# Reordering the per-step work of the dense phases on the Pool, Scalar and Vector engines (row norms, square sums, residual and LayerNorm chain)

A Trainium2 kernel in raw Bass, reviewed for correctness before it was run.

## The reference

~~~python
import numpy as np
import jax
import jax.numpy as jnp
def _softmax(x, axis=-1):
    return jax.nn.softmax(x, axis=axis)
def _gelu(x):
    return jax.nn.gelu(x, approximate=True)
def _silu(x):
    return jax.nn.silu(x)
def _sigmoid(x):
    return jax.nn.sigmoid(x)
def _layernorm(x, axis=-1, eps=1e-05):
    m = jnp.mean(x, axis=axis, keepdims=True)
    v = jnp.var(x, axis=axis, keepdims=True)
    return (x - m) / jnp.sqrt(v + eps)
def _scatter_add(tgt, idx, src, axis=0):
    return tgt.at[idx].add(src)
def _segment_sum(src, seg, n):
    return jax.ops.segment_sum(src, seg, n)
kernel_name = 'mk_gnn_resnorm_d4_gnn_r64_220398'
def setup_inputs(seed: int=0):
    np.random.seed(seed)
    _w = jnp.asarray
    def _rec_inputs():
        import jax
        import jax.numpy as jnp
        _gk = jax.random.key(seed)
        x = -0.0003713 + 1 * jax.random.normal(jax.random.fold_in(_gk, 1), (50000, 128), jnp.float32)
        _s = jax.random.randint(jax.random.fold_in(_gk, 2), (6250,), 0, 50000, jnp.int32)
        _d = jax.random.randint(jax.random.fold_in(_gk, 3), (6250,), 0, 50000, jnp.int32)
        _loop = jnp.arange(50000, dtype=jnp.int32)
        src = jnp.concatenate([_s, _d, _loop])
        dst = jnp.concatenate([_d, _s, _loop])
        _o = jnp.argsort(dst, stable=True)
        src = src[_o]
        dst = dst[_o]
        return (x, src, dst)
    x, src, dst = _rec_inputs()
    def _L0_gnn_setup():
        import jax, jax.numpy as jnp
        import numpy as np
        N = 100000
        E = 12500
        D = 128
        OUT = 128
        key = jax.random.key(seed)
        k = jax.random.split(key, 6)
        x = jax.random.normal(k[0], (N, D), dtype=jnp.float32)
        edge_index = jax.random.randint(k[1], (2, E), 0, N, dtype=jnp.int64)
        Wl = jax.random.normal(k[2], (D, OUT), dtype=jnp.float32) / np.sqrt(D)
        bl = jax.random.normal(k[3], (OUT,), dtype=jnp.float32) * 0.01
        Wr = jax.random.normal(k[4], (D, OUT), dtype=jnp.float32) / np.sqrt(D)
        br = jax.random.normal(k[5], (OUT,), dtype=jnp.float32) * 0.01
        return {'x': x, 'edge_index': edge_index, 'Wl': Wl, 'bl': bl, 'Wr': Wr, 'br': br}
    _L0_gnn_all = _L0_gnn_setup()
    _L0_gnn_in = {k: v for k, v in _L0_gnn_all.items() if k in ('Wl', 'bl', 'Wr', 'br')}
    del _L0_gnn_all
    def _L1_gnn_setup():
        import jax, jax.numpy as jnp
        import numpy as np
        N_NODES = 50000
        N_EDGES = 9375
        DIM_H = 128
        LN_EPS = 1e-05
        def _layer_norm(x, gamma, beta):
            mu = jnp.mean(x, axis=-1, keepdims=True)
            var = jnp.mean(jnp.square(x - mu), axis=-1, keepdims=True)
            return gamma * (x - mu) * jax.lax.rsqrt(var + LN_EPS) + beta
        key = jax.random.key(seed)
        ks = jax.random.split(key, 8)
        s = 1.0 / np.sqrt(DIM_H)
        return {'nodes': jax.random.normal(ks[0], (N_NODES, DIM_H), jnp.float32), 'W_msg': jax.random.normal(ks[1], (DIM_H, DIM_H), jnp.float32) * s, 'b_msg': jnp.zeros((DIM_H,), jnp.float32), 'w_ih': jax.random.normal(ks[2], (3 * DIM_H, DIM_H), jnp.float32) * s, 'w_hh': jax.random.normal(ks[3], (3 * DIM_H, DIM_H), jnp.float32) * s, 'b_ih': jnp.zeros((3 * DIM_H,), jnp.float32), 'b_hh': jnp.zeros((3 * DIM_H,), jnp.float32), 'ln_gamma': jnp.ones((DIM_H,), jnp.float32), 'ln_beta': jnp.zeros((DIM_H,), jnp.float32), 'edge_src': jax.random.randint(ks[4], (N_EDGES,), 0, N_NODES, jnp.int32), 'edge_dst': jax.random.randint(ks[5], (N_EDGES,), 0, N_NODES, jnp.int32)}
    _L1_gnn_all = _L1_gnn_setup()
    _L1_gnn_in = {k: v for k, v in _L1_gnn_all.items() if k in ('W_msg', 'b_msg', 'w_ih', 'w_hh', 'b_ih', 'b_hh', 'ln_gamma', 'ln_beta')}
    del _L1_gnn_all
    def _L2_gnn_setup():
        import jax, jax.numpy as jnp
        import numpy as np
        N = 50000
        E = 12500
        IN_DIM = 128
        OUT_DIM = 128
        key = jax.random.key(seed)
        k1, k2, k3, k4, k5, k6 = jax.random.split(key, 6)
        x = jax.random.normal(k1, (N, IN_DIM), dtype=jnp.float32)
        edge_index = jax.random.randint(k2, (2, E), 0, N, dtype=jnp.int64)
        bound = 1.0 / np.sqrt(IN_DIM)
        w_self = jax.random.uniform(k3, (OUT_DIM, IN_DIM), minval=-bound, maxval=bound, dtype=jnp.float32)
        b_self = jax.random.uniform(k4, (OUT_DIM,), minval=-bound, maxval=bound, dtype=jnp.float32)
        w_neigh = jax.random.uniform(k5, (OUT_DIM, IN_DIM), minval=-bound, maxval=bound, dtype=jnp.float32)
        b_neigh = jax.random.uniform(k6, (OUT_DIM,), minval=-bound, maxval=bound, dtype=jnp.float32)
        return {'x': x, 'edge_index': edge_index, 'w_self': w_self, 'b_self': b_self, 'w_neigh': w_neigh, 'b_neigh': b_neigh}
    _L2_gnn_all = _L2_gnn_setup()
    _L2_gnn_in = {k: v for k, v in _L2_gnn_all.items() if k in ('w_self', 'b_self', 'w_neigh', 'b_neigh')}
    del _L2_gnn_all
    def _L3_gnn_setup():
        import jax, jax.numpy as jnp
        import numpy as np
        N = 10000
        E = 10000
        D = 128
        EPS = 1e-08
        def _gcn_conv(x, src, dst, deg_isqrt, W, b, n):
            h = x @ W
            norm = deg_isqrt[src] * deg_isqrt[dst]
            msgs = h[src] * norm[:, None]
            out = jax.ops.segment_sum(msgs, dst, num_segments=n)
            return out + b
        def _pairnorm_pn(x):
            norm = jnp.sqrt(jnp.sum(x * x, axis=1, keepdims=True)) + EPS
            return x / norm
        key = jax.random.key(seed)
        ks = jax.random.split(key, 8)
        x = jax.random.normal(ks[0], (N, D), dtype=jnp.float32)
        edge_index = jax.random.randint(ks[1], (2, E), 0, N, dtype=jnp.int64)
        scale = 1.0 / np.sqrt(D)
        W1 = jax.random.normal(ks[2], (D, D), dtype=jnp.float32) * scale
        b1 = jnp.zeros((D,), dtype=jnp.float32)
        W2 = jax.random.normal(ks[3], (D, D), dtype=jnp.float32) * scale
        b2 = jnp.zeros((D,), dtype=jnp.float32)
        W3 = jax.random.normal(ks[4], (D, D), dtype=jnp.float32) * scale
        b3 = jnp.zeros((D,), dtype=jnp.float32)
        return {'x': x, 'edge_index': edge_index, 'W1': W1, 'b1': b1, 'W2': W2, 'b2': b2, 'W3': W3, 'b3': b3}
    _L3_gnn_all = _L3_gnn_setup()
    _L3_gnn_in = {k: v for k, v in _L3_gnn_all.items() if k in ('W1', 'b1', 'W2', 'b2', 'W3', 'b3')}
    del _L3_gnn_all
    return {'x': x, 'src': src, 'dst': dst, 'L0_gnn_Wl': _L0_gnn_in['Wl'], 'L0_gnn_bl': _L0_gnn_in['bl'], 'L0_gnn_Wr': _L0_gnn_in['Wr'], 'L0_gnn_br': _L0_gnn_in['br'], 'L1_gnn_W_msg': _L1_gnn_in['W_msg'], 'L1_gnn_b_msg': _L1_gnn_in['b_msg'], 'L1_gnn_w_ih': _L1_gnn_in['w_ih'], 'L1_gnn_w_hh': _L1_gnn_in['w_hh'], 'L1_gnn_b_ih': _L1_gnn_in['b_ih'], 'L1_gnn_b_hh': _L1_gnn_in['b_hh'], 'L1_gnn_ln_gamma': _L1_gnn_in['ln_gamma'], 'L1_gnn_ln_beta': _L1_gnn_in['ln_beta'], 'L2_gnn_w_self': _L2_gnn_in['w_self'], 'L2_gnn_b_self': _L2_gnn_in['b_self'], 'L2_gnn_w_neigh': _L2_gnn_in['w_neigh'], 'L2_gnn_b_neigh': _L2_gnn_in['b_neigh'], 'L3_gnn_W1': _L3_gnn_in['W1'], 'L3_gnn_b1': _L3_gnn_in['b1'], 'L3_gnn_W2': _L3_gnn_in['W2'], 'L3_gnn_b2': _L3_gnn_in['b2'], 'L3_gnn_W3': _L3_gnn_in['W3'], 'L3_gnn_b3': _L3_gnn_in['b3']}
def reference(x, src, dst, L0_gnn_Wl, L0_gnn_bl, L0_gnn_Wr, L0_gnn_br, L1_gnn_W_msg, L1_gnn_b_msg, L1_gnn_w_ih, L1_gnn_w_hh, L1_gnn_b_ih, L1_gnn_b_hh, L1_gnn_ln_gamma, L1_gnn_ln_beta, L2_gnn_w_self, L2_gnn_b_self, L2_gnn_w_neigh, L2_gnn_b_neigh, L3_gnn_W1, L3_gnn_b1, L3_gnn_W2, L3_gnn_b2, L3_gnn_W3, L3_gnn_b3):
    import jax
    import jax.numpy as jnp
    def _L0_gnn_ref(x, edge_index, Wl, bl, Wr, br):
        import jax, jax.numpy as jnp
        import numpy as np
        N = 100000
        E = 12500
        D = 128
        OUT = 128
        n = x.shape[0]
        tgt = edge_index[0]
        nbr = edge_index[1]
        agg_sum = jax.ops.segment_sum(x[nbr], tgt, num_segments=n)
        deg = jax.ops.segment_sum(jnp.ones((edge_index.shape[1],), x.dtype), tgt, num_segments=n)
        agg = agg_sum / jnp.maximum(deg, 1.0)[:, None]
        out = jax.nn.relu(x @ Wl + bl + agg @ Wr + br)
        norm = jnp.linalg.norm(out, axis=1, keepdims=True) + 1e-06
        return out / norm
    def _L1_gnn_ref(nodes, W_msg, b_msg, w_ih, w_hh, b_ih, b_hh, ln_gamma, ln_beta, edge_src, edge_dst):
        import jax, jax.numpy as jnp
        import numpy as np
        N_NODES = 50000
        N_EDGES = 9375
        DIM_H = 128
        LN_EPS = 1e-05
        def _layer_norm(x, gamma, beta):
            mu = jnp.mean(x, axis=-1, keepdims=True)
            var = jnp.mean(jnp.square(x - mu), axis=-1, keepdims=True)
            return gamma * (x - mu) * jax.lax.rsqrt(var + LN_EPS) + beta
        n_nodes = nodes.shape[0]
        msg_e = nodes[edge_src] @ W_msg.T + b_msg
        messages = jax.ops.segment_sum(msg_e, edge_dst, num_segments=n_nodes)
        msg = messages + jnp.mean(nodes, axis=0)
        gi = msg @ w_ih.T + b_ih
        gh = nodes @ w_hh.T + b_hh
        i_r, i_z, i_n = jnp.split(gi, 3, axis=-1)
        h_r, h_z, h_n = jnp.split(gh, 3, axis=-1)
        r = jax.nn.sigmoid(i_r + h_r)
        z = jax.nn.sigmoid(i_z + h_z)
        n = jnp.tanh(i_n + r * h_n)
        h_next = (1.0 - z) * n + z * nodes
        out = _layer_norm(h_next, ln_gamma, ln_beta)
        out = out + messages
        return out
    def _L2_gnn_ref(x, edge_index, w_self, b_self, w_neigh, b_neigh):
        import jax, jax.numpy as jnp
        import numpy as np
        N = 50000
        E = 12500
        IN_DIM = 128
        OUT_DIM = 128
        src = edge_index[0]
        dst = edge_index[1]
        n = x.shape[0]
        agg = jax.ops.segment_sum(x[src], dst, num_segments=n)
        deg = jax.ops.segment_sum(jnp.ones((src.shape[0],), dtype=x.dtype), dst, num_segments=n)
        deg = jnp.maximum(deg, 1.0)[:, None]
        mean_neigh = agg / deg
        return x @ w_self.T + b_self + mean_neigh @ w_neigh.T + b_neigh
    def _L3_gnn_ref(x, edge_index, W1, b1, W2, b2, W3, b3):
        import jax, jax.numpy as jnp
        import numpy as np
        N = 10000
        E = 10000
        D = 128
        EPS = 1e-08
        def _gcn_conv(x, src, dst, deg_isqrt, W, b, n):
            h = x @ W
            norm = deg_isqrt[src] * deg_isqrt[dst]
            msgs = h[src] * norm[:, None]
            out = jax.ops.segment_sum(msgs, dst, num_segments=n)
            return out + b
        def _pairnorm_pn(x):
            norm = jnp.sqrt(jnp.sum(x * x, axis=1, keepdims=True)) + EPS
            return x / norm
        n = x.shape[0]
        loops = jnp.arange(n, dtype=edge_index.dtype)
        src = jnp.concatenate([edge_index[0], loops])
        dst = jnp.concatenate([edge_index[1], loops])
        deg = jax.ops.segment_sum(jnp.ones_like(dst, dtype=x.dtype), dst, num_segments=n)
        deg_isqrt = jnp.where(deg > 0, jax.lax.rsqrt(jnp.maximum(deg, 1.0)), 0.0)
        prev = x
        for W, b in ((W1, b1), (W2, b2)):
            x = _gcn_conv(x, src, dst, deg_isqrt, W, b, n)
            x = _pairnorm_pn(x)
            x = x + prev
            prev = x
            x = jax.nn.gelu(x, approximate=False)
        return _gcn_conv(x, src, dst, deg_isqrt, W3, b3, n)
    edge_index = jnp.stack([src, dst])
    x = _layernorm(x + _L0_gnn_ref(x, edge_index, L0_gnn_Wl, L0_gnn_bl, L0_gnn_Wr, L0_gnn_br), axis=-1)
    x = _layernorm(x + _L1_gnn_ref(x, L1_gnn_W_msg, L1_gnn_b_msg, L1_gnn_w_ih, L1_gnn_w_hh, L1_gnn_b_ih, L1_gnn_b_hh, L1_gnn_ln_gamma, L1_gnn_ln_beta, src, dst), axis=-1)
    x = _layernorm(x + _L2_gnn_ref(x, edge_index, L2_gnn_w_self, L2_gnn_b_self, L2_gnn_w_neigh, L2_gnn_b_neigh), axis=-1)
    x = _layernorm(x + _L3_gnn_ref(x, edge_index, L3_gnn_W1, L3_gnn_b1, L3_gnn_W2, L3_gnn_b2, L3_gnn_W3, L3_gnn_b3), axis=-1)
    return x
_drawn_inputs = setup_inputs
def setup_inputs(seed=0):
    import zlib
    import numpy as np
    out = dict(_drawn_inputs(seed))
    spreads = {'L1_gnn_b_msg': (0.0, 0.1),
     'L1_gnn_b_ih': (0.0, 0.27),
     'L1_gnn_b_hh': (0.0, 0.402),
     'L1_gnn_ln_gamma': (1.0, 0.2),
     'L1_gnn_ln_beta': (0.0, 0.1),
     'L3_gnn_b1': (0.0, 2.0),
     'L3_gnn_b2': (0.0, 0.8),
     'L3_gnn_b3': (0.0, 0.1)}
    factors = {'L0_gnn_bl': 64.0, 'L0_gnn_br': 64.0}
    for name, (base, spread) in spreads.items():
        noise = np.random.default_rng([zlib.crc32(name.encode()), seed]).standard_normal(out[name].shape)
        drawn = base * np.exp(spread * noise) if base else spread * noise
        out[name] = jnp.asarray(drawn.astype(out[name].dtype))
    for name, factor in factors.items():
        out[name] = (out[name] * factor).astype(out[name].dtype)
    return out
~~~

## The kernel before

This version passed the check below.

Parts that the change does not touch are left out, as marked.

~~~python
from contextlib import ExitStack
import concourse.bass as bass
from concourse import mybir
ALU = mybir.AluOpType
ACT = mybir.ActivationFunctionType
AX = mybir.AxisListType
F32 = mybir.dt.float32
F16 = mybir.dt.float16
BF16 = mybir.dt.bfloat16
I32 = mybir.dt.int32
P = 128
D = 128
N = 50000
E = 62500
A = 4
BLK = P * A
NB = -(-N // BLK)
LAST = N - BLK
SHIFT = ((NB - 1) * BLK - LAST) // A
COLS = NB * A
R = 6
S = 3
EP = 125
EJ = E // EP
C = 4
G2 = 2 * C
PR = 8
MAXR = -(-EJ // (2 * PR))
KP = MAXR * 2 * PR
MAXT = -(-E // (P * G2))
KC = MAXT * G2
TRASH = N
ZROWS = 6
ROWS = 396 * P
BIG = float(1 << 24)
FILL = -2.0 * BIG
HOT = 5
HJ = 25
L0, L1, L2, CV1, CV2, CV3 = range(6)
PHASES = 6
LN_EPS = 1e-5
NORM_EPS = {L0: 1e-6, CV1: 1e-8, CV2: 1e-8}
STAGES = {
# ... lines 44 to 88 left out
STORES = {L0: 2, L1: 2, L2: 2, CV1: 3, CV2: 2, CV3: 1}
NORMED = (L0, L1, L2, CV3)
FINAL = {L0: 6, L1: 9, L2: 5, CV1: 5, CV2: 5, CV3: 5}
DEPTH = 3
def stores_before(ph, slot):
    return 16 * sum(STORES[q] for q in range(ph)) * len(range(slot, NB, R))
def build(nc, x, src, dst, Wl, bl, Wr, br, W_msg, b_msg, w_ih, w_hh, b_ih, b_hh, gamma, beta,
          w_self, b_self, w_neigh, b_neigh, W1, b1, W2, b2, W3, b3, out):
    with ExitStack() as ctx:
        def sb(name, shape, dt=F32):
            return ctx.enter_context(nc.sbuf_tensor(name, shape, dt))
        def sem(name):
            return ctx.enter_context(nc.semaphore(name))
        def table(name, rows):
            return nc.dram_tensor(name, [rows, D], F32, kind="Internal").ap()
        x1, x2, y3, h1, y4, y5 = (table(n, N) for n in ("x1", "x2", "y3", "h1", "y4", "y5"))
        sums = [table("sum_even", ROWS), table("sum_odd", ROWS)]
        lists = nc.dram_tensor("lists", [P * KC + P * KP, 2], I32, kind="Internal").ap()
        OWN = [x, x1, x2, y3, h1, y3]
        SOURCE = [x, x1, x2, y3, y4, y5]
        RESULT = [x1, x2, y3, y4, y5, out]
# ... lines 110 to 125 left out
        BIAS = {L0: bl_, L2: bself_, CV1: bc1_, CV2: bc2_, CV3: bc3_}
# ... lines 127 to 135 left out
        SCALE = {L0: inv_s, L2: inv_d, CV1: dis, CV2: dis, CV3: dis}
        SEED = {L0: own_n, L1: own_n, L2: own_n1, CV1: own_n1, CV2: own_n1}
# ... lines 138 to 143 left out
        ROOMS = 3 * R + 13 * S
# ... lines 145 to 215 left out
        bank = [ctx.enter_context(nc.psum_tensor(f"bank{i}", [P, BLK], F32)) for i in range(8)]
# ... lines 217 to 281 left out
        def _(sp):
# ... lines 283 to 321 left out
            def store_h1(k):
                after(sp, "residual", CV1, k)
                alone(sp)
                sp.dma_start(rows_of(h1, k), res[:, k.s3, :]).then_inc(stored[k.slot], 16)
            def store_result(ph, k):
                if k.last():
# ... lines 328 to 337 left out
            def dense(ph):
# ... lines 339 to 342 left out
                def step(k):
                    if not isinstance(k.b, int) or k.b + 1 < NB:
                        load(ph, k.back(-1))
                    if ph in SEED and k.back(FINAL[ph] + 2).exists():
                        store_seed(ph, k.back(FINAL[ph] + 2))
                    if k.back(FINAL[ph] + 1).exists():
                        store_result(ph, k.back(FINAL[ph] + 1))
                    if ph == CV1 and k.back(FINAL[ph]).exists() and not k.back(FINAL[ph]).last():
                        store_h1(k.back(FINAL[ph]))
                steps(sp, step, FINAL[ph] + DEPTH)
# ... lines 353 to 357 left out
        def _(pool):
# ... lines 359 to 391 left out
            def deal(q, g, first=False):
                if not first:
                    pool.wait_ge(s_dealt[g], q * (16 * PR))
                    alone(pool)
                at_ = bass.ds(q * (2 * PR) + g * PR, PR)
                pool.tensor_copy(deal_now[:, g, :], deal_i[:, at_])
                pool.tensor_copy(pairs_now[:, g, :, :], pairs[:, at_, :]).then_inc(s_deal_staged, 1)
                pool.wait_ge(s_deal_staged, q * 2 + (g + 1))
                alone(pool)
                for j in range(PR):
                    pool.indirect_dma_start(lists, bass.IndirectOffsetOnAxis(ap=deal_now[:, g, j:j + 1], axis=0),
                                            pairs_now[:, g, j, :], None).then_inc(s_dealt[g], 16)
            deal(0, 0, first=True)
# ... lines 405 to 412 left out
            def gather(ph, q, g):
                pool.wait_ge(staged[ph], q * 2 + (g + 1))
                alone(pool)
                if not (isinstance(q, int) and q == 0):
                    pool.wait_ge(summed_eq[ph], q * 2 + (g - 1))
                    alone(pool)
                for c in range(C):
                    pool.indirect_dma_start(rows_in[:, g, c, :], None, SOURCE[ph],
                                            bass.IndirectOffsetOnAxis(ap=idx_now[:, g, c:c + 1], axis=0)
                                            ).then_inc(landed[ph][g], 16)
            def add(ph, q, g, first=False):
# ... lines 424 to 431 left out
                for c in range(C):
                    pool.indirect_dma_start(sums[ph % 2], bass.IndirectOffsetOnAxis(ap=to_now[:, room, c:c + 1], axis=0),
                                            rows_sum[:, room, c, :], None, compute_op=ALU.add).then_inc(added[ph], 16)
            def aggregate(ph):
                if ph == L0:
                    pool.wait_ge(s_zeroed, 32)
                else:
                    for slot in range(R):
                        pool.wait_ge(stored[slot], stores_before(ph, slot))
# ... lines 441 to 448 left out
                add(ph, last_turn, 1)
                pool.wait_ge(added[ph], turns * (32 * C))
                alone(pool)
                pool.memset(pass_mark[:, :], 0.0).then_inc(s_pass_done, 1)
            def power(ph, k, out_, in_, i, needs, gives):
                after(pool, needs, ph, k)
                pool.tensor_tensor(out_[:, k.slot, :], in_[:, k.slot, :], powers[:, i, :], ALU.pow).then_inc(stage[gives], 1)
            def prescale(k):
                after(pool, "own_added", L0, k)
                after(pool, "turned", L0, k.back(S))
                pool.tensor_tensor(v3(scaled[:, k.s3, :]), v3(sm[:, k.s3, :]), cols(SCALE[L0], k),
                                   ALU.mult).then_inc(stage["prescaled"], 1)
            def operand(ph, k):
                after_loads(pool, ph, k)
                after(pool, "residual", ph, k.back(R))
                if ph == L2:
                    pool.tensor_tensor(v3(extra[:, k.slot, :]), v3(own[:, k.slot, :]), each(BIAS[L2]),
                                       ALU.add).then_inc(stage["own_ready"], 1)
                    return
                pool.tensor_tensor(v3(extra[:, k.slot, :]), v3(own[:, k.slot, :]), cols(dis_inv, k),
                                   ALU.mult).then_inc(stage["own_ready"], 1)
            def seeds(ph, k):
                after(pool, "result", ph, k)
                after_stores(pool, ph, k.back(S))
                pool.tensor_tensor(v3(seed[:, k.s3, :]), v3(result[:, k.s3, :]), cols(SEED[ph], k),
                                   ALU.mult).then_inc(stage["seeded"], 1)
            def dense(ph):
                def step(k):
                    j = k.back(FINAL[ph] - 1)
                    if ph in NORMED and j.exists():
                        power(ph, j, rs, ve, 0, "var_eps", "rstd")
                    if k.exists():
                        if ph == L0:
                            prescale(k)
                        if ph in (L2, CV1, CV3):
                            operand(ph, k)
                    if ph in NORM_EPS and k.back(3).exists():
                        power(ph, k.back(3), nrm, ss, 1, "squared", "norm")
                    if ph in SEED and k.back(FINAL[ph] + 1).exists():
                        seeds(ph, k.back(FINAL[ph] + 1))
                steps(pool, step, FINAL[ph] + DEPTH)
            def dense_gru(k):
                if k.back(7).exists():
                    power(L1, k.back(7), rs_1, ve_1, 0, "var_eps1", "rstd1")
                j = k.back(3)
                if j.exists():
                    after_loads(pool, L1, j)
                    after(pool, "message", L1, j)
                    after(pool, "residual", L1, j.back(R))
                    pool.tensor_tensor(extra[:, j.slot, :], own[:, j.slot, :], scaled[:, j.s3, :],
                                       ALU.add).then_inc(stage["own_message"], 1)
                    after(pool, "own_message", L1, j)
                    pool.tensor_tensor(v3(extra[:, j.slot, :]), v3(extra[:, j.slot, :]), each(beta_),
                                       ALU.add).then_inc(stage["own_ready"], 1)
                j = k.back(4)
                if j.exists():
                    after(pool, "candidate", L1, j)
                    after(pool, "update", L1, j)
                    after(pool, "turned_out", L1, j)
                    after(pool, "state_turned", L1, j.back(S))
                    pool.tensor_tensor(kept[:, j.s3, :], own_T[:, j.slot, :], new[:, j.s3, :],
                                       ALU.subtract).then_inc(stage["old_less_new"], 1)
                    after(pool, "old_less_new", L1, j)
                    pool.tensor_tensor(kept[:, j.s3, :], kept[:, j.s3, :], update[:, j.s3, :],
                                       ALU.mult).then_inc(stage["kept"], 1)
                if k.back(8).exists():
                    power(L1, k.back(8), rs, ve, 0, "var_eps", "rstd")
            for ph in range(PHASES):
                aggregate(ph)
                if ph == L0:
                    pool.wait_ge(s_roots, 1)
                if ph == L1:
                    steps(pool, dense_gru, FINAL[ph] + DEPTH)
                else:
                    dense(ph)
        @block.tensor
        def _(pe):
# ... lines 526 to 561 left out
            def sum_equal(ph, q, g, first=False):
                room = g % 2
                pe.wait_ge(matched[ph], q * 2 + (g + 1))
                pe.wait_ge(landed[ph][room], q * (16 * C) + (16 * C if g >= 0 else 0))
                if not first:
                    pe.wait_ge(rows_out[ph], q * 2 + (g - 1))
# ... lines 568 to 572 left out
            def count_keys(ph, q, g, first=False):
                if ph == L0:
                    for c in range(C):
                        key_hist(q * G2 + (g * C + c), c % 2, first=first and c == 0)
            def aggregate(ph):
                keys(ph, 0, 0, first=True)
# ... lines 579 to 596 left out
            def turn(ph, k):
# ... lines 598 to 600 left out
                for a in range(A):
                    if ph in (L0, L2):
                        nc.tensor.transpose(sub(bank[k.two], a), sub(own[:, k.slot, :], a), ident[:, :])
                    last = nc.tensor.transpose(sub(bank[2 + k.two], a), sub(scaled[:, k.s3, :], a), ident[:, :])
                last.then_inc(stage["turned"], 1)
            def multiply(ph, k):
                after(pe, "turned_out", ph, k)
                if ph == L0:
                    after(pe, "relued", ph, k.back(2))
                else:
                    after(pe, "residual", ph, k.back(3 if ph in (CV1, CV2) else 2))
                into = product_bank(ph, k)
                w_sum = {L0: straight[:, 1, :], L2: weights_T[:, 8, :], CV1: straight[:, 2, :], CV2: straight[:, 3, :],
                         CV3: straight[:, 4, :]}[ph]
                w_own = {L0: straight[:, 0, :], L2: weights_T[:, 7, :]}.get(ph)
                for a in range(A):
                    if ph != L2:
                        nc.tensor.matmul(sub(into, a), ident[:, :], rows_bc[:, BIAS[ph], :], start=True, stop=False)
                    if w_own is not None:
                        nc.tensor.matmul(sub(into, a), sub(own_T[:, k.slot, :], a), w_own, start=ph == L2, stop=False)
                    last = nc.tensor.matmul(sub(into, a), sub(gT[:, k.s3, :], a), w_sum, start=False, stop=True)
                last.then_inc(stage["product"], 1)
            def column_sums(k):
                after(pe, "result", L0, k)
                w = inv_n[:, 1:2] if k.last() else inv_n[:, 0:1]
                for a in range(A):
                    last = nc.tensor.matmul(bank[6][:, 0:1], sub(result[:, k.s3, :], a), w,
                                            start=isinstance(k.b, int) and k.b == 0 and a == 0, stop=True,
                                            skip_group_check=True)
                last.then_inc(stage["summed"], 1)
            def dense(ph):
                def step(k):
                    if k.back(1).exists():
                        turn(ph, k.back(1))
                    if k.back(2).exists():
                        multiply(ph, k.back(2))
                    if ph == L0 and k.back(6).exists():
                        column_sums(k.back(6))
                steps(pe, step, FINAL[ph] + DEPTH)
            def dense_gru(k):
# ... lines 641 to 648 left out
                if j.exists():
                    after(pe, "state", L1, j)
                    after(pe, "state_out", L1, j.back(1))
                    ahead = j.back(-3)
                    after(pe, "msg_out", L1, ahead if ahead.exists() else Blk(NB - 1, NB - 1, (NB - 1) // R))
                    for a in range(A):
                        last = nc.tensor.transpose(sub(bank[3], a), sub(kept[:, j.s3, :], a), ident[:, :])
# ... lines 656 to 687 left out
            for ph in range(PHASES):
                aggregate(ph)
                if ph == L1:
# ... lines 691 to 696 left out
                    steps(pe, dense_gru, FINAL[ph] + DEPTH)
                else:
                    dense(ph)
        @block.scalar
        def _(act):
# ... lines 702 to 715 left out
                group(ph, 0, 1, first=True)
                with act.Fori(1, turns) as q:
                    group(ph, q, 0)
                    group(ph, q, 1)
            def turned_out(ph, k):
                after(act, "turned", ph, k)
                if ph in (L0, L2):
                    after(act, "product", ph, k.back(R))
                    nc.scalar.copy(own_T[:, k.slot, :], bank[k.two][:, :])
                after(act, "product", ph, k.back(S))
                nc.scalar.copy(gT[:, k.s3, :], bank[2 + k.two][:, :]).then_inc(stage["turned_out"], 1)
            def prescale(ph, k):
                after_loads(act, ph, k)
                after(act, "turned", ph, k.back(S))
                for a in range(A):
                    last = nc.scalar.activation(sub(scaled[:, k.s3, :], a), sub(sm[:, k.s3, :], a), ACT.Copy,
                                                scale=col(SCALE[ph], k, a))
                last.then_inc(stage["prescaled"], 1)
            def squares(ph, k):
                after(act, "product", ph, k)
                rows = product_bank(ph, k)
                if ph == L0:
                    after(act, "residual", ph, k.back(S))
                    nc.scalar.activation(r[:, k.s3, :], rows[:, :], ACT.Relu).then_inc(stage["relued"], 1)
                    after(act, "relued", ph, k)
                    rows = r[:, k.s3, :]
                for a in range(A):
                    last = nc.scalar.activation(junk_sq[:, k.s3, a, :], sub(rows, a), ACT.Square,
                                                accum_out=ss[:, k.slot, a:a + 1])
                last.then_inc(stage["squared"], 1)
            def gelu(ph, k):
                after(act, "residual", ph, k)
                after(act, "result", ph, k.back(S))
                nc.scalar.activation(r[:, k.s3, :], res[:, k.s3, :], ACT.Gelu).then_inc(stage["gelued"], 1)
            def dense(ph):
                def step(k):
                    if ph in NORM_EPS and k.back(3).exists():
                        squares(ph, k.back(3))
                    if k.back(1).exists():
                        turned_out(ph, k.back(1))
                    if ph in (CV1, CV2) and k.back(4).exists():
                        gelu(ph, k.back(4))
                    if ph in (L2, CV3) and k.exists():
                        prescale(ph, k)
                if ph in (CV1, CV2):
                    nc.scalar.preload_act_table(ACT.Gelu)
                steps(act, step, FINAL[ph] + DEPTH)
            def dense_gru(k):
                if k.exists():
                    after(act, "turned", L1, k)
                    after(act, "gates_zn", L1, k.back(R))
                    after(act, "old_less_new", L1, k.back(R))
                    nc.scalar.copy(own_T[:, k.slot, :], bank[0][:, :])
                    after(act, "product", L1, k.back(S))
                    nc.scalar.copy(gT[:, k.s3, :], bank[1][:, :]).then_inc(stage["turned_out"], 1)
                j = k.back(6)
                if j.exists():
                    after(act, "state_turned", L1, j)
                    after(act, "stats1", L1, j.back(S))
                    after(act, "normed1", L1, j.back(S))
                    nc.scalar.copy(state[:, j.s3, :], bank[3][:, :]).then_inc(stage["state_out"], 1)
                j = k.back(4)
                if j.exists():
                    after(act, "candidate_in", L1, j)
                    after(act, "state", L1, j.back(S))
                    nc.scalar.activation(new[:, j.s3, :], cand[:, j.s3, :], ACT.Tanh, bias=gate_c[:, 2:3]
                                         ).then_inc(stage["candidate"], 1)
                j = k.back(7)
                if j.exists():
                    after(act, "shifted1", L1, j)
                    after(act, "state_out", L1, j)
                    after(act, "result", L1, j.back(S))
                    for a in range(A):
                        last = nc.scalar.activation(sub(res[:, j.s3, :], a), sub(state[:, j.s3, :], a), ACT.Identity,
                                                    bias=nb_1[:, j.slot, a:a + 1], scale=rs_1[:, j.slot, a:a + 1])
                    last.then_inc(stage["normed1"], 1)
                j = k.back(FINAL[L1] + 1)
# ... lines 793 to 814 left out
            for ph in range(PHASES):
# ... lines 816 to 820 left out
                if ph == L1:
                    act.wait_ge(s_gate_c, 1)
                    nc.scalar.preload_act_table(ACT.Sigmoid)
                    steps(act, dense_gru, FINAL[ph] + DEPTH)
                else:
                    dense(ph)
        @block.vector
        def _(dve):
# ... lines 829 to 833 left out
            V = nc.vector
# ... lines 835 to 858 left out
            link(V.tensor_copy(rank, place_i))
            link(V.tensor_scalar(place_f[0:EP, :], rank[0:EP, 0:EJ], 65536.0, -BIG, ALU.mult, ALU.add))
            for i in range(2):
                last = V.tensor_tensor(pack[i][0:EP, :], place_f[0:EP, :], ends_f[i][0:EP, :], ALU.add)
            link(last)
            for i in range(2):
                last = V.tensor_tensor(pack[i][0:EP, :], pack[i][0:EP, :], differ[0:EP, :], ALU.mult)
            link(last)
            link(V.tensor_scalar(place_f[0:EP, :], differ[0:EP, :], -FILL, FILL, ALU.mult, ALU.add))
            for i in range(2):
                last = V.tensor_tensor(pack[i][0:EP, :], pack[i][0:EP, :], place_f[0:EP, :], ALU.add)
# ... lines 870 to 874 left out
            with dve.Fori(0, deals) as q:
                for h in range(2):
# ... lines 877 to 880 left out
                    for i in range(2):
                        V.tensor_copy(packed[i][:, bass.ds(q * (2 * PR) + h * PR, PR)], top8[:, i, :])
                    for i in range(2):
                        last = V.match_replace(pack[i], top8[:, i, :], pack[i], FILL)
# ... lines 885 to 960 left out
            def numbers():
# ... lines 962 to 978 left out
                link(V.reciprocal(dis[:, :], dis_inv[:, :]))
                link(V.tensor_tensor(dis[:, :], dis[:, :], deg_gcn[:, :], ALU.mult))
                link(V.tensor_tensor(dis_inv[:, :], dis_inv[:, :], dis[:, :], ALU.add))
                link(V.tensor_scalar(dis_inv[:, :], dis_inv[:, :], 0.5, None, ALU.mult))
                V.reciprocal(dis[:, :], dis_inv[:, :]).then_inc(s_roots, 1)
            def stage_in(ph, q, g, first=False):
                key = 0 if ph == L0 else 1
                at_ = bass.ds(q * G2 + g * C, C)
                if not first:
                    dve.wait_ge(landed[ph][g], q * (16 * C))
                V.tensor_copy(idx_now[:, g, :], gidx[:, key, at_])
                V.tensor_copy(key_now[:, g, :], key_f[:, key, at_]).then_inc(staged[ph], 1)
            def match(ph, q, g, first=False):
# ... lines 992 to 999 left out
                for c in range(C):
                    n = (c + 1) * P
                    last = V.scalar_tensor_tensor(out=junk[:, c, 0:n], in0=equal[:, room, c, 0:n], scalar=1.0,
                                                  in1=earlier[:, c, 0:n], op0=ALU.mult, op1=ALU.mult,
                                                  accum_out=n_earlier[:, room, c:c + 1])
                last.then_inc(picked[ph], 1)
# ... lines 1006 to 1008 left out
                dve.wait_ge(picked[ph], q * 8 + (4 * g + 2))
                V.tensor_tensor(pick[:, room, 2, :], pick[:, room, 0, :], pick[:, room, 1, :], ALU.mult).then_inc(picked[ph], 1)
                dve.wait_ge(picked[ph], q * 8 + (4 * g + 3))
                V.tensor_tensor(pick[:, room, 0, :], pick[:, room, 2, :], key_now[:, room, :], ALU.add).then_inc(picked[ph], 1)
# ... lines 1013 to 1016 left out
            def aggregate(ph):
# ... lines 1018 to 1036 left out
                if ph == L0:
                    numbers()
            def row_stats(ph, k, rows, bn6, tag=""):
                for a in range(A):
                    last = V.bn_stats(bn6[:, k.slot, a, :], sub(rows, a))
                last.then_inc(stage["stats" + tag], 1)
            def mean_variance(ph, k, bn6, mv, tag=""):
                after(dve, "stats" + tag, ph, k)
                alone(dve)
                for a in range(A):
                    last = V.bn_aggr(mv[:, k.slot, a, :], bn6[:, k.slot, a, :])
                last.then_inc(stage["aggr" + tag], 1)
            def variance_eps(ph, k, mv, ve, tag=""):
                after(dve, "aggr" + tag, ph, k)
                V.tensor_scalar(ve[:, k.slot, :], mv[:, k.slot, :, 1], LN_EPS, None, ALU.add).then_inc(stage["var_eps" + tag], 1)
            def shift(ph, k, mv, rs, nb, tag=""):
                V.scalar_tensor_tensor(out=nb[:, k.slot, :], in0=mv[:, k.slot, :, 0], scalar=-1.0, in1=rs[:, k.slot, :],
                                       op0=ALU.mult, op1=ALU.mult).then_inc(stage["shifted" + tag], 1)
            def norm_eps(ph, k):
                after(dve, "norm", ph, k)
                V.tensor_scalar(nrm_e[:, k.slot, :], nrm[:, k.slot, :], NORM_EPS[ph], None, ALU.add).then_inc(stage["norm_eps"], 1)
            def norm_inv(ph, k):
                after(dve, "norm_eps", ph, k)
                V.reciprocal(nrm_inv[:, k.slot, :], nrm_e[:, k.slot, :]).then_inc(stage["norm_inv"], 1)
            def residual_scaled(ph, k):
                x_ = extra[:, k.slot, :] if ph == CV1 else own[:, k.slot, :]
                after(dve, "norm_inv", ph, k)
                if ph == L0:
                    after(dve, "squared", ph, k)
                    rows = r[:, k.s3, :]
                else:
                    after(dve, "product", ph, k)
                    after(dve, "gelued", ph, k.back(S))
                    rows = product_bank(ph, k)
                if ph == CV1:
                    after(dve, "own_ready", ph, k)
                    after_stores(dve, ph, k.back(S))
                for a in range(A):
                    last = V.scalar_tensor_tensor(out=sub(res[:, k.s3, :], a), in0=sub(rows, a),
                                                  scalar=nrm_inv[:, k.slot, a:a + 1], in1=sub(x_, a),
                                                  op0=ALU.mult, op1=ALU.add)
                last.then_inc(stage["residual"], 1)
            def residual(ph, k):
                after(dve, "product", ph, k)
                after(dve, "own_ready", ph, k)
                V.tensor_tensor(res[:, k.s3, :], product_bank(ph, k)[:, :], extra[:, k.slot, :],
                                ALU.add).then_inc(stage["residual"], 1)
            def finish(ph, k):
                if ph in NORMED:
                    after(dve, "shifted", ph, k)
                else:
                    after(dve, "gelued", ph, k)
                if ph in SEED:
                    after(dve, "seeded", ph, k.back(S))
                if ph == L0:
                    after(dve, "summed", ph, k.back(S))
                after_stores(dve, ph, k.back(S))
                rs_ = (rsd if ph == L2 else rs)[:, k.slot, :]
                for a in range(A):
                    if ph in NORMED:
                        last = V.tensor_scalar(sub(result[:, k.s3, :], a), sub(res[:, k.s3, :], a), rs_[:, a:a + 1],
                                               nb[:, k.slot, a:a + 1], ALU.mult, ALU.add)
                    else:
                        last = V.tensor_scalar(sub(result[:, k.s3, :], a), sub(r[:, k.s3, :], a), col(dis, k, a), None, ALU.mult)
                last.then_inc(stage["result"], 1)
            def own_added(k):
                after_loads(dve, L0, k)
                for a in range(A):
                    last = V.scalar_tensor_tensor(out=sub(sm[:, k.s3, :], a), in0=sub(own[:, k.slot, :], a),
                                                  scalar=col(own_n, k, a), in1=sub(sm[:, k.s3, :], a),
                                                  op0=ALU.mult, op1=ALU.add)
                last.then_inc(stage["own_added"], 1)
            def prescale(ph, k):
                after_loads(dve, ph, k)
                after(dve, "turned", ph, k.back(S))
                for a in range(A):
                    last = V.tensor_scalar(sub(scaled[:, k.s3, :], a), sub(sm[:, k.s3, :], a), col(dis, k, a), None, ALU.mult)
                last.then_inc(stage["prescaled"], 1)
            def dense_normed(ph):
                end = FINAL[ph]
                def step(k):
                    if ph == L0 and k.back(end - 2).exists():
                        norm_eps(ph, k.back(end - 2))
                    if k.back(end - 1).exists():
                        mean_variance(ph, k.back(end - 1), bn6, mv)
                    if ph == L0 and k.back(end - 2).exists():
                        norm_inv(ph, k.back(end - 2))
                    j = k.back(end)
                    if j.exists():
                        after(dve, "rstd", ph, j)
                        if ph == L2:
                            V.tensor_tensor(rsd[:, j.slot, :], rs[:, j.slot, :], dis[:, bass.ds(j.b * A, A)],
                                            ALU.mult).then_inc(stage["rstd_dis"], 1)
                        else:
                            shift(ph, j, mv, rs, nb)
                    if k.back(end - 1).exists():
                        variance_eps(ph, k.back(end - 1), mv, ve)
                    if ph == L0 and k.exists():
                        own_added(k)
                    if ph == L2 and j.exists():
                        after(dve, "rstd_dis", ph, j)
                        shift(ph, j, mv, rsd, nb)
                    if k.back(end - 2).exists():
                        if ph == L0:
                            residual_scaled(ph, k.back(end - 2))
                        else:
                            residual(ph, k.back(end - 2))
                    if j.exists():
                        finish(ph, j)
                    if k.back(end - 2).exists():
                        after(dve, "residual", ph, k.back(end - 2))
                        row_stats(ph, k.back(end - 2), res[:, k.back(end - 2).s3, :], bn6)
                steps(dve, step, end + DEPTH)
            def dense_gelu(ph):
                def step(k):
                    if k.back(4).exists():
                        norm_eps(ph, k.back(4))
                    if k.exists():
                        prescale(ph, k)
                    if k.back(4).exists():
                        norm_inv(ph, k.back(4))
                    if k.back(5).exists():
                        finish(ph, k.back(5))
                    if k.back(4).exists():
                        residual_scaled(ph, k.back(4))
                steps(dve, step, FINAL[ph] + DEPTH)
            def dense_gru(k):
                hidden, inner, outer, end = k.back(4), k.back(7), k.back(8), k.back(9)
                if hidden.exists():
                    j = hidden
                    after(dve, "gates_rh", L1, j)
                    after(dve, "reset", L1, j)
                    after(dve, "candidate", L1, j.back(S))
                    V.scalar_tensor_tensor(out=cand[:, j.s3, :], in0=bank[5][:, :], scalar=gate_b[:, 1, 2:3],
                                           in1=r[:, j.s3, :], op0=ALU.add, op1=ALU.mult).then_inc(stage["reset_hidden"], 1)
                if inner.exists():
                    mean_variance(L1, inner, bn6_1, mv_1, "1")
                if hidden.exists():
                    j = hidden
                    after(dve, "gates_zn", L1, j)
                    after(dve, "reset_hidden", L1, j)
                    V.tensor_tensor(cand[:, j.s3, :], cand[:, j.s3, :], bank[7][:, :], ALU.add).then_inc(stage["candidate_in"], 1)
                if inner.exists():
                    variance_eps(L1, inner, mv_1, ve_1, "1")
                if outer.exists():
                    j = outer
                    after(dve, "normed1", L1, j)
                    V.tensor_tensor(v3(res[:, j.s3, :]), v3(res[:, j.s3, :]), each(gamma_), ALU.mult).then_inc(stage["scaled1"], 1)
                j = k.back(1)
                if j.exists():
# ... lines 1187 to 1189 left out
                    for a in range(A):
                        last = V.scalar_tensor_tensor(out=sub(scaled[:, j.s3, :], a), in0=rows_bc[:, bmsg_, :],
                                                      scalar=col(deg_d, j, a), in1=sub(bank[2], a), op0=ALU.mult, op1=ALU.add)
                    last.then_inc(stage["message"], 1)
                if outer.exists():
                    j = outer
                    after(dve, "scaled1", L1, j)
                    after(dve, "own_ready", L1, j)
                    V.tensor_tensor(res[:, j.s3, :], res[:, j.s3, :], extra[:, j.slot, :], ALU.add).then_inc(stage["residual"], 1)
                if end.exists():
                    after(dve, "rstd", L1, end)
                    shift(L1, end, mv, rs, nb)
                if inner.exists():
                    after(dve, "rstd1", L1, inner)
                    shift(L1, inner, mv_1, rs_1, nb_1, "1")
                if outer.exists():
                    after(dve, "residual", L1, outer)
                    row_stats(L1, outer, res[:, outer.s3, :], bn6)
                j = k.back(5)
                if j.exists():
# ... lines 1210 to 1212 left out
                if outer.exists():
                    mean_variance(L1, outer, bn6, mv)
                if end.exists():
                    finish(L1, end)
                if outer.exists():
                    variance_eps(L1, outer, mv, ve)
                j = k.back(6)
                if j.exists():
                    after(dve, "state_out", L1, j)
                    row_stats(L1, j, state[:, j.s3, :], bn6_1, "1")
            for ph in range(PHASES):
                if ph == L1:
# ... lines 1225 to 1232 left out
                elif ph in NORMED:
                    dense_normed(ph)
                else:
                    dense_gelu(ph)
_INS = ['x', 'src', 'dst', 'L0_gnn_Wl', 'L0_gnn_bl', 'L0_gnn_Wr', 'L0_gnn_br', 'L1_gnn_W_msg', 'L1_gnn_b_msg',
# ... lines 1238 to 1240 left out
def kernel(**inputs):
# ... lines 1242 to 1247 left out
    for name in _INS:
        a = _np.ascontiguousarray(inputs[name])
        arrays[f"in_{name}_dram"] = a
        args.append(nc.dram_tensor(f"in_{name}_dram", a.shape, _mybir.dt.from_np(a.dtype), kind="ExternalInput").ap())
    args.append(nc.dram_tensor("out_0_dram", (N, D), _mybir.dt.float32, kind="ExternalOutput").ap())
# ... lines 1253 to 1256 left out
~~~

## The change

The change shortens the critical path of the software-pipelined dense phases without altering the arithmetic. In L2 and CV3 the Vector engine adds the residual first in each step, so the product bank returns to the TensorEngine sooner and the small LayerNorm steps follow. In CV1 and CV2 the Scalar engine evacuates the transposed operand before it squares the product, and Pool scales the seeds before it takes the norm. L0 keeps its previous order, and `dense_normed` names its three pipeline blocks `early`, `late` and `j`.

~~~diff
--- before.py
+++ after.py
@@ -481,12 +481,14 @@
                         if ph == L0:
                             prescale(k)
                         if ph in (L2, CV1, CV3):
                             operand(ph, k)
-                    if ph in NORM_EPS and k.back(3).exists():
+                    if ph == L0 and k.back(3).exists():
                         power(ph, k.back(3), nrm, ss, 1, "squared", "norm")
                     if ph in SEED and k.back(FINAL[ph] + 1).exists():
                         seeds(ph, k.back(FINAL[ph] + 1))
+                    if ph in (CV1, CV2) and k.back(3).exists():
+                        power(ph, k.back(3), nrm, ss, 1, "squared", "norm")
                 steps(pool, step, FINAL[ph] + DEPTH)
             def dense_gru(k):
                 if k.back(7).exists():
                     power(L1, k.back(7), rs_1, ve_1, 0, "var_eps1", "rstd1")
@@ -748,12 +750,14 @@
                 after(act, "result", ph, k.back(S))
                 nc.scalar.activation(r[:, k.s3, :], res[:, k.s3, :], ACT.Gelu).then_inc(stage["gelued"], 1)
             def dense(ph):
                 def step(k):
-                    if ph in NORM_EPS and k.back(3).exists():
+                    if ph == L0 and k.back(3).exists():
                         squares(ph, k.back(3))
                     if k.back(1).exists():
                         turned_out(ph, k.back(1))
+                    if ph in (CV1, CV2) and k.back(3).exists():
+                        squares(ph, k.back(3))
                     if ph in (CV1, CV2) and k.back(4).exists():
                         gelu(ph, k.back(4))
                     if ph in (L2, CV3) and k.exists():
                         prescale(ph, k)
@@ -1114,39 +1118,47 @@
                 last.then_inc(stage["prescaled"], 1)
             def dense_normed(ph):
                 end = FINAL[ph]
                 def step(k):
-                    if ph == L0 and k.back(end - 2).exists():
-                        norm_eps(ph, k.back(end - 2))
-                    if k.back(end - 1).exists():
-                        mean_variance(ph, k.back(end - 1), bn6, mv)
-                    if ph == L0 and k.back(end - 2).exists():
-                        norm_inv(ph, k.back(end - 2))
-                    j = k.back(end)
-                    if j.exists():
-                        after(dve, "rstd", ph, j)
-                        if ph == L2:
-                            V.tensor_tensor(rsd[:, j.slot, :], rs[:, j.slot, :], dis[:, bass.ds(j.b * A, A)],
-                                            ALU.mult).then_inc(stage["rstd_dis"], 1)
-                        else:
+                    early, late, j = k.back(end - 2), k.back(end - 1), k.back(end)
+                    if ph == L0:
+                        if early.exists():
+                            norm_eps(ph, early)
+                        if late.exists():
+                            mean_variance(ph, late, bn6, mv)
+                        if early.exists():
+                            norm_inv(ph, early)
+                        if j.exists():
+                            after(dve, "rstd", ph, j)
                             shift(ph, j, mv, rs, nb)
-                    if k.back(end - 1).exists():
-                        variance_eps(ph, k.back(end - 1), mv, ve)
-                    if ph == L0 and k.exists():
-                        own_added(k)
-                    if ph == L2 and j.exists():
-                        after(dve, "rstd_dis", ph, j)
-                        shift(ph, j, mv, rsd, nb)
-                    if k.back(end - 2).exists():
-                        if ph == L0:
-                            residual_scaled(ph, k.back(end - 2))
-                        else:
-                            residual(ph, k.back(end - 2))
+                        if late.exists():
+                            variance_eps(ph, late, mv, ve)
+                        if k.exists():
+                            own_added(k)
+                        if early.exists():
+                            residual_scaled(ph, early)
+                    else:
+                        if early.exists():
+                            residual(ph, early)
+                        if late.exists():
+                            mean_variance(ph, late, bn6, mv)
+                        if j.exists():
+                            after(dve, "rstd", ph, j)
+                            if ph == L2:
+                                V.tensor_tensor(rsd[:, j.slot, :], rs[:, j.slot, :], dis[:, bass.ds(j.b * A, A)],
+                                                ALU.mult).then_inc(stage["rstd_dis"], 1)
+                            else:
+                                shift(ph, j, mv, rs, nb)
+                        if late.exists():
+                            variance_eps(ph, late, mv, ve)
+                        if ph == L2 and j.exists():
+                            after(dve, "rstd_dis", ph, j)
+                            shift(ph, j, mv, rsd, nb)
                     if j.exists():
                         finish(ph, j)
-                    if k.back(end - 2).exists():
-                        after(dve, "residual", ph, k.back(end - 2))
-                        row_stats(ph, k.back(end - 2), res[:, k.back(end - 2).s3, :], bn6)
+                    if early.exists():
+                        after(dve, "residual", ph, early)
+                        row_stats(ph, early, res[:, early.s3, :], bn6)
                 steps(dve, step, end + DEPTH)
             def dense_gelu(ph):
                 def step(k):
                     if k.back(4).exists():
~~~

## The check

The check is the build for the chip, then a run in the instruction-level simulator with its race detector on. The run must end, and the outputs must be finite and agree with the reference within bounds. The ways it can end:

A. it passes
B. a data race: two accesses to the same memory (SBUF, PSUM or DRAM) that nothing orders, a PSUM bank conflict among them
C. a semaphore race: a wait that different increments can meet, or an increment or clear that is not ordered with a wait and can change what the wait sees
D. deadlock or hang: instructions wait on each other for ever, whether the build finds the cycle, the simulator stops, or the run times out
E. NaN or inf turns up in an output or on the way
F. wrong values: finite, but they differ from the reference by more than the check allows
G. a read of memory that was never written or still holds another tile's data, or an access out of bounds
H. the build refuses the kernel: no space, an operand or instruction that the hardware rules do not allow, or a check of the builder such as low-precision accumulation
I. the chip stops the program with an error

## The review, before the run

The arithmetic and the number of `then_inc` calls per block are unchanged. What can break is order: a cycle of waits, or a fence that the old order supplied for free.

**Deadlock, CV1/CV2.**
- Pool step k now runs `seeds(k-6)` before the norm of k-3. `seeds` needs `result` of k-6, which is Vector step k-1. That step needs the norm of k-5, which is Pool step k-2. There is slack.
- The store wait in `seeds` is for block k-9, whose seed store SP issues at its step k-2.
- Scalar step k runs `turned_out(k-1)` before `squares(k-3)`. PE step k issues `turn(k-1)` before `multiply(k-2)`, so it does not need this step's squares. No cycle.

**Deadlock, L2/CV3.** Vector step k starts with `residual(k-3)`. It needs `product` from PE step k-1, which waits for `residual` of k-5, and `own_ready` from Pool step k-3. All are earlier. `rstd` of k-5 comes from Pool step k-1 after `var_eps` of Vector step k-1. Safe.

**PSUM.** In CV1/CV2 `residual_scaled` waits `norm_inv`, hence norm, hence `squared`. The Scalar and Vector reads of a product bank therefore stay ordered. PE still waits for `residual` before it reuses a bank. Safe.

**Small buffers.** `ss`, `nrm`, `mv`, `ve`, `rs`, `nb`, `bn6` and `rsd` have six slots, with waits in between. `junk_sq` has three slots; its reuse is ordered through `product` of k, `residual` of k-3 and `squared` of k-3. Safe.

**`res`, three slots: least trust.** With `FINAL` 5, step k writes block k-3 in `residual`, and `finish` reads block k-5. Blocks b and b+3 share a slot. In L2, at step 5:
- `finish(0)` reads slot 0 in four `tensor_scalar`.
- `after(dve, "residual", ph, early)` then waits for `residual(2)`, which was issued before `finish(0)`. It proves nothing about that read.
- Four `bn_stats` on block 2 follow, signalling `stats`.

Step 6 then begins with `residual(3)`, which overwrites slot 0. Its waits are:
- `product` of block 3. PE got there through `turned_out` of 3 and `residual` of 1. Neither implies `result` of 0.
- `own_ready` of block 3, issued at Pool step 3 after `residual` of block -3, which does not exist.

No semaphore orders the read in `finish(0)` before the write in `residual(3)`. The same holds for every later block of L2, and again in CV3.

In the old order `mean_variance(late)` came first. Its `after(dve, "stats" + tag, ph, k)` waited for `bn_stats` issued after `finish` on the same in-order engine. That wait fenced the slot by accident, and L0 still has it. The new order puts the write ahead of the fence, and `residual` has no `after(dve, "result", ph, k.back(S))` of its own.

The remaining question is whether the detector accepts queue order alone for a write after a read on one engine. The Vector queue is strict FIFO, so values should come out right. The Trainium skill's page "VectorE: DVE Perf Modes" says that the drain between operations is not a data-visibility fence, though it measures only read-after-write. The kernel guards the same kind of case elsewhere: Scalar waits for its own `normed1` before it overwrites `state`. `junk` and `junk_sq` also avoid back-to-back overlap on one engine. This suggests that same-engine order is not assumed.

**Numerics, shapes, initialisation.** Operands and index expressions are identical, and no new buffer is read.

Chances: A 37%, B 54%, C 2%, D 3%, E 1%, F 1%, G 1%, H 1%, I 0%.

Forecast: B

## The result

The version failed with a data race.

~~~text
RaceCondition: Single-core race (core 0)
WRITE(arena) without proper synchronization with prior op READ(arena) which is DVE instruction #8391, but this WRITE is only synchronized with DVE instructions through #8390.
Prior Instruction I-17223 : DVE TensorScalarPtr wait:S[shifted]>=197 out=[dt.float32@arena_set+18432:[[29184, 128], [1, 128]]] in=[dt.float32@arena_set+16896:[[29184, 128], [1, 128]], dt.float32@rsd_set:[[24, 128], [1, 1]], dt.float32@nb_set:[[24, 128], [1, 1]]] op0=AluOpType.mult reverse0=False op1=AluOpType.add reverse1=False apply_transpose=False is_tensor_scalar_addr=False is_scalar_tensor_tensor=False is_tensor_tensor_scan=False negate_second_output=False 
Current Instruction I-17234 : DVE TensorTensor wait:S[own_ready]>=102 out=[dt.float32@arena_set+16896:[[29184, 128], [1, 512]]] in=[dt.float32@bank5_set:[[512, 128], [1, 512]], dt.float32@arena_set+7680:[[29184, 128], [1, 512]]] op=AluOpType.add  update:S[residual]++1
~~~

## The repair

A later version passed the same check. Against the failing version:

~~~diff
--- before.py
+++ after.py
@@ -1075,18 +1075,19 @@
                 if ph == CV1:
                     after(dve, "own_ready", ph, k)
                     after_stores(dve, ph, k.back(S))
                 for a in range(A):
                     last = V.scalar_tensor_tensor(out=sub(res[:, k.s3, :], a), in0=sub(rows, a),
                                                   scalar=nrm_inv[:, k.slot, a:a + 1], in1=sub(x_, a),
                                                   op0=ALU.mult, op1=ALU.add)
                 last.then_inc(stage["residual"], 1)
             def residual(ph, k):
+                after(dve, "result", ph, k.back(S))
                 after(dve, "product", ph, k)
                 after(dve, "own_ready", ph, k)
                 V.tensor_tensor(res[:, k.s3, :], product_bank(ph, k)[:, :], extra[:, k.slot, :],
                                 ALU.add).then_inc(stage["residual"], 1)
             def finish(ph, k):
                 if ph in NORMED:
                     after(dve, "shifted", ph, k)
                 else:
                     after(dve, "gelued", ph, k)
~~~

## Why

The fault is a write-after-read on one slot of `res`, with both accesses on the Vector engine and no semaphore between them.

`res` has `S = 3` slots, chosen by `k.s3`. L2 has `FINAL` 5, so in `dense_normed` step k handles `early` = block k-3, `late` = k-4 and `j` = k-5. Block b and block b+3 share a slot.

**Which blocks the message names.**
- `NB` is 98, the ceiling of 50000 / 512.
- `shifted` rises once per block in L0 and again in L1, so it stands at 196 before L2. `wait:S[shifted]>=197` is therefore L2 block 0. The operand `rsd_set` also belongs to L2 alone.
- `own_ready` rises 98 times in L1 and not in L0. `wait:S[own_ready]>=102` is 98 + 4, the fourth block of L2, which is block 3.

These counts fit the message exactly, although the body of `after` is left out.

**Order of events.** At step 5 the Vector engine issues `residual` for block 2, then `mean_variance` for block 1. Next come the `rsd` product for block 0, `variance_eps` for block 1 and `shift` for block 0. `finish` for block 0 follows; its first `tensor_scalar` reads `res` at `arena_set+16896`. That is the prior instruction, DVE #8391.

Its own wait on `shifted` covers work up to the `shift` just before it, which fits "only synchronized with DVE instructions through #8390".

Next comes `after(dve, "residual", ph, early)` for block 2. Its increment was issued before `finish`, so it covers nothing new. Four `bn_stats` follow.

Step 6 opens with `residual` for block 3. It writes 512 elements at `arena_set+16896`, the same slot. Its waits are on `product` and `own_ready` of block 3, and neither depends on `result` of block 0. The detector does not count queue order between these two Vector instructions as synchronisation and stops.

**Why the earlier version passed.** There each step of L2 and CV3 began with `mean_variance(ph, k.back(end - 1), bn6, mv)`. It waits for `stats` of block k-4, signalled by the `bn_stats` at the end of step k-1. Those were issued after `finish` of block k-6, the block whose slot `residual` of block k-3 overwrites. That wait carried an ordering that `residual` never stated. Moving `residual(ph, early)` ahead of `mean_variance(ph, late, bn6, mv)` removed it.

**The repair.** It is one line in `residual`: `after(dve, "result", ph, k.back(S))`. The `result` increment sits on the last of `finish`'s four `tensor_scalar` for block k-3, so the wait covers every read of the slot. The producing instruction is earlier in the same queue, so no cycle arises.

Only the `else` branch of `dense_normed` calls `residual`, so the line serves L2 and CV3 alike. It supplies the missing order, so it cures the fault, and the new instruction order stays. The repaired version passed and nothing else differs. The reordering of squares, norms and seeds in CV1 and CV2 therefore has nothing to do with the failure.

**Not settled.** The tool stopped at the first race. By the code, later blocks of L2, and CV3 from its block 3 on, had the same gap, but no run above shows it. No run shows what values the failing version would have given.

## On a chip

Harm is unlikely, but nothing shown settles it. The Vector queue is strict FIFO (Trainium skill, the page "PSUM — Partial Sum Buffer"), and by the code three more `tensor_scalar` and four `bn_stats` stand between the first read and the write; only four `bn_stats` follow the last read. The stale-data cases that the skill measured between Vector instructions are reads after writes, not this case, so the order is not stated as guaranteed either.

## The review in hindsight

The review was right, down to the blocks: `finish(0)` against `residual(3)` in L2. The step that decided it was listing every wait of the moved `residual` and asking whether any implies `result` of block 0. It then compared this with the old order, where the wait on `stats` "fenced the slot by accident".

The one open point was whether queue order would satisfy the detector for a write after a read. The review weighed it from the code without settling it: Scalar waits for its own `normed1`, with `after(act, "normed1", L1, j.back(S))`, before it overwrites `state`. That is the same hazard on one engine, guarded explicitly. Given that line, 37% for a pass was generous.

## What to carry to other kernels

When instructions on one engine are reordered, list for each moved write the last readers of the slot it overwrites, and find the wait that covers them. A wait that served another purpose may have been the only fence. Here the simulator's race detector reported a write after a read on the Vector engine that no semaphore ordered, so put a wait on the reader's own signal beside the write that reuses the slot.
